# A change to a kernel

A Trainium2 kernel in Tile for eight cores. Each change is traced through the code before it is run; then its result is given, and at the end why.

## The inputs

From the reference program:

~~~python
kernel_name = 'mk_decoder_postln_d1_seqx_r4_25ef60'
~~~

The reference program's inputs, by name, type and shape, before any split over the cores:

~~~text
x: bfloat16 [32, 256, 256]
ctx_1024: bfloat16 [32, 256, 256]
L0_attn_W_in: bfloat16 [1024, 256]
L0_attn_b_in: bfloat16 [1024]
L0_attn_conv_w: bfloat16 [512, 1, 3]
L0_attn_conv_b: bfloat16 [512]
L0_attn_W_x: bfloat16 [96, 512]
L0_attn_W_dt: bfloat16 [512, 64]
L0_attn_b_dt: bfloat16 [512]
L0_attn_A_log: bfloat16 [512, 16]
L0_attn_W_out: bfloat16 [256, 512]
L0_attn_b_out: bfloat16 [256]
L0_xattn_w_q: bfloat16 [256, 256]
L0_xattn_b_q: bfloat16 [256]
L0_xattn_w_k: bfloat16 [256, 256]
L0_xattn_b_k: bfloat16 [256]
L0_xattn_w_v: bfloat16 [256, 256]
L0_xattn_b_v: bfloat16 [256]
L0_xattn_w_o: bfloat16 [256, 256]
L0_xattn_b_o: bfloat16 [256]
L0_ffn_w1: bfloat16 [8, 256, 704]
L0_ffn_w3: bfloat16 [8, 256, 704]
L0_ffn_w2: bfloat16 [8, 704, 256]
~~~

## The kernel

This version passes the check below.

~~~python
import numpy as np
import ml_dtypes
import concourse.bass as bass
from concourse import mybir
from concourse.replica_groups import PhysicalAddress, get_dma_mask_from_physical, logical_to_physical_core_id
F32 = mybir.dt.float32
BF = mybir.dt.bfloat16
F16 = mybir.dt.float16
AF = mybir.ActivationFunctionType
OP = mybir.AluOpType
AX = mybir.AxisListType
PSUM = bass.MemoryType.PSUM
NBLK = 8
NMAC = 4
NST = 16
def input_shard_spec():
    ax = ("core_a", "core_b", "hbm")
    return {"x": (ax, None, None), "ctx_1024": (ax, None, None)}
def _constants():
    ident = np.eye(128, dtype=np.float32)
    ones0 = np.zeros((128, 512), np.float32)
    ones0[0] = 1.0
    cm = np.zeros((128, 2, 128), np.float32)
    cm[0:4] = 1.0
    for j in range(3):
        for t in range(8):
            for c in range(16):
                if t - 2 + j < 0 and c % 4 == 0:
                    cm[j, 0, t * 16 + c] = 0.0
    i2 = np.zeros((128, 2, 256), np.float32)
    for k in range(2):
        i2[:, k, k * 128:(k + 1) * 128] = 2.0 * ident
    allc = np.concatenate([ident, ones0, cm.reshape(128, -1), i2.reshape(128, -1)], axis=1)
    return allc.astype(ml_dtypes.bfloat16)
def kernel(tc, ins, outs):
    nc = tc.nc
    V, S, G, T, SP = nc.vector, nc.scalar, nc.gpsimd, nc.tensor, nc.sync
    out = outs[0]
    const_np = _constants()
    NCC = const_np.shape[1]
    ctab = nc.inline_tensor(const_np, name="ctab")
    gb = nc.dram_tensor("gb", [NMAC, 8, 128, 512], BF)
    bcd = nc.dram_tensor("bcd", [NBLK, 2, 32, 64], BF)
    from contextlib import ExitStack
    with ExitStack() as es:
        def pool(name, bufs=1, **kw):
            return es.enter_context(tc.tile_pool(name=name, bufs=bufs, **kw))
        P1 = pool("persist")
        big = pool("big", 2, space=PSUM)
        yps = pool("yps", 1, space=PSUM)
        mmp = pool("mmp", 3, space=PSUM)
        def mm():
            return mmp.tile([128, 512], F32, name="mm")
        FE = pool("fe", 8)
        FE2 = pool("fe2", 2)
        AB = pool("ab", 2)
        BCp = pool("bc", 2)
        cst = P1.tile([128, NCC], BF, name="cst")
        SP.dma_start(out=cst[:], in_=ctab[:])
        ident = cst[:, 0:128]
        E0 = cst[:, 128:640]
        cmask = cst[:, 640:896].rearrange("p (a b) -> p a b", a=2)
        I2 = cst[:, 896:1408].rearrange("p (a b) -> p a b", a=2)
        xr = P1.tile([128, NMAC, 2, 256], BF, name="xr")
        xflat = ins["x"][:, :, :].flatten_outer_dims()
        xv = xflat.rearrange("(bp c m t) k -> m bp c t k", bp=2, c=8, m=NMAC)
        for m in (0, 3, 1, 2):
            for bp in range(2):
                (SP if bp == 0 else S).dma_start(out=xr[:, m, bp, :], in_=xv[m, bp])
        xT = P1.tile([128, 2, 66, 16], BF, name="xT")
        wcT = P1.tile([128, 3, 2, 512], BF, name="wcT")
        wrT = P1.tile([128, 2, 512], BF, name="wrT")
        wbT = P1.tile([128, 8, 128], BF, name="wbT")
        wxT = P1.tile([128, 4, 96], BF, name="wxT")
        wdT = P1.tile([128, 4, 128], BF, name="wdT")
        woutT = P1.tile([128, 4, 256], BF, name="woutT")
        boutr = P1.tile([128, 256], BF, name="boutr")
        wqT = P1.tile([128, 3, 512], BF, name="wqT")
        woT = P1.tile([128, 2, 256], BF, name="woT")
        bor = P1.tile([128, 256], BF, name="bor")
        diagA = P1.tile([128, 4, NST, 128], BF, name="diagA")
        kT = P1.tile([128, 4, 1024], BF, name="kT")
        va = P1.tile([128, 8, 16, 17], BF, name="va")
        xp = P1.tile([128, NBLK, 128], BF, name="xp")
        mhalf = P1.tile([128, 2], F32, name="mhalf")
        eps = 1e-5
        mneg = P1.tile([128, 4, 128], BF, name="mneg")
        G.memset(mhalf[:], -0.5)
        G.memset(xp[96:128], 0.0)
        G.memset(xp[96:97], 1.0)
        G.memset(boutr[:], 0.0)
        G.memset(bor[:], 0.0)
        G.memset(wqT[:], 0.0)
        G.memset(xT[:, :, 0:2, :], 0.0)
        G.memset(va[:, :, :, 16:17], 1.0)
        G.memset(mneg[:], 0.0)
        SP.dma_start(out=boutr[0:1, :], in_=ins["L0_attn_b_out"][:].unsqueeze(0))
        SP.dma_start(out=bor[0:1, :], in_=ins["L0_xattn_b_o"][:].unsqueeze(0))
        ev_i = [0]
        def evac(out_, in_, mul=None, eng=None):
            ev_i[0] += 1
            e = eng or ("V" if ev_i[0] % 2 else "S")
            if e == "V":
                if mul is None:
                    V.tensor_copy(out=out_, in_=in_)
                else:
                    V.tensor_scalar(out=out_, in0=in_, scalar1=mul, scalar2=None, op0=OP.mult)
            else:
                S.activation(out=out_, in_=in_, func=AF.Copy, scale=1.0 if mul is None else mul)
        def mmb(n):
            t = mmp.tile([128, 8, 128], BF, name="mm")
            return t
        with tc.tile_pool(name="setup", bufs=1) as P2:
            def xtrans(m):
                for bp in range(2):
                    ps = mmb(2)
                    for k in range(2):
                        T.transpose(out=ps[:, k, :], in_=xr[:, m, bp, k * 128:(k + 1) * 128], identity=ident)
                    for k in range(2):
                        evac(xT[:, k, 2 + 16 * m:18 + 16 * m, bp * 8:bp * 8 + 8],
                             ps[:, k, :].rearrange("p (c t) -> p t c", c=8))
            win = P2.tile([128, 8, 256], BF, name="win")
            SP.dma_start(out=win[:, 0:4], in_=ins["L0_attn_W_in"][0:512, :].rearrange("(p a) k -> p a k", a=4))
            S.dma_start(out=win[:, 4:8], in_=ins["L0_attn_W_in"][512:1024, :].rearrange("(p a) k -> p a k", a=4))
            cw = P2.tile([128, 4, 3], BF, name="cw")
            SP.dma_start(out=cw[:], in_=ins["L0_attn_conv_w"][:, :, :].rearrange("(p a) o j -> p a (o j)", a=4))
            cb = P2.tile([128, 4], BF, name="cb")
            SP.dma_start(out=cb[:], in_=ins["L0_attn_conv_b"][:].rearrange("(p a) -> p a", a=4))
            bi = P2.tile([128, 2, 4], BF, name="bi")
            SP.dma_start(out=bi[:, 0], in_=ins["L0_attn_b_in"][0:512].rearrange("(p a) -> p a", a=4))
            SP.dma_start(out=bi[:, 1], in_=ins["L0_attn_b_in"][512:1024].rearrange("(p a) -> p a", a=4))
            wxn = P2.tile([96, 512], BF, name="wxn")
            S.dma_start(out=wxn[:], in_=ins["L0_attn_W_x"][:, :])
            wdn = P2.tile([128, 4, 128], BF, name="wdn")
            G.memset(wdn[:], 0.0)
            S.dma_start(out=wdn[:, :, 0:64], in_=ins["L0_attn_W_dt"][:, :].rearrange("(p a) r -> p a r", a=4))
            S.dma_start(out=wdn[:, :, 96:97], in_=ins["L0_attn_b_dt"][:].rearrange("(p a o) -> p a o", a=4, o=1))
            al = P2.tile([128, 4, NST], BF, name="al")
            S.dma_start(out=al[:], in_=ins["L0_attn_A_log"][:, :].rearrange("(p a) n -> p a n", a=4))
            xtrans(0)
            xtrans(3)
            for k in range(2):
                V.tensor_copy(
                    out=xT[:, k, 0:2, :].rearrange("p t (b c) -> p t b c", b=4)[:, :, :, 1:4],
                    in_=xT[:, k, 64:66, :].rearrange("p t (b c) -> p t b c", b=4)[:, :, :, 0:3])
            cwf = P2.tile([128, 4, 3], F32, name="cwf")
            V.tensor_copy(out=cwf[:], in_=cw[:])
            wj = P2.tile([128, 3, 4, 256], BF, name="wj")
            for j in range(3):
                for a in range(4):
                    V.tensor_scalar(out=wj[:, j, a, :], in0=win[:, a, :], scalar1=cwf[:, a, j:j + 1], scalar2=None, op0=OP.mult)
            wbn = P2.tile([128, 8, 128], BF, name="wbn")
            G.memset(wbn[:], 0.0)
            V.tensor_tensor(out=wbn[:, 0:4, 0:3], in0=cw[:], in1=bi[:, 0, :].unsqueeze(2).broadcast_to([128, 4, 3]), op=OP.mult)
            V.tensor_copy(out=wbn[:, 0:4, 3:4], in_=cb[:].unsqueeze(2))
            V.tensor_copy(out=wbn[:, 4:8, 3:4], in_=bi[:, 1, :].unsqueeze(2))
            for j in range(3):
                ps = mmb(8)
                for k in range(2):
                    for a in range(4):
                        T.transpose(out=ps[:, k * 4 + a, :], in_=wj[:, j, a, k * 128:(k + 1) * 128], identity=ident)
                evac(wcT[:, j].rearrange("p k (a c) -> p (k a) c", a=4), ps[:])
            ps = mmb(8)
            for a in range(8):
                T.transpose(out=ps[:, a, :], in_=wbn[:, a, :], identity=ident)
            evac(wbT[:], ps[:])
            ps = mmb(8)
            for k in range(2):
                for a in range(4):
                    T.transpose(out=ps[:, k * 4 + a, :], in_=win[:, 4 + a, k * 128:(k + 1) * 128], identity=ident)
            evac(wrT[:].rearrange("p k (a c) -> p (k a) c", a=4), ps[:])
            ps = mmb(8)
            for a in range(4):
                T.transpose(out=ps[:, a, 0:96], in_=wxn[:].rearrange("r (p a) -> r a p", a=4)[:, a, :], identity=ident[0:96, 0:96])
            V.tensor_scalar(out=wxT[:], in0=ps[:, 0:4, 0:96], scalar1=0.5, scalar2=None, op0=OP.mult)
            V.tensor_scalar(out=wxT[:, :, 64:80], in0=wxT[:, :, 64:80], scalar1=0.5, scalar2=None, op0=OP.mult)
            ps = mmb(8)
            for a in range(4):
                T.transpose(out=ps[:, a, :], in_=wdn[:, a, :], identity=ident)
            evac(wdT[:], ps[:, 0:4, :])
            ea = P2.tile([128, 4, NST], F32, name="ea")
            S.activation(out=ea[:], in_=al[:], func=AF.Exp)
            G.tensor_tensor(out=diagA[:].rearrange("p a n c -> p (a n) c"),
                            in0=ident.unsqueeze(1).broadcast_to([128, 64, 128]),
                            in1=ea[:].rearrange("p a n -> p (a n)").unsqueeze(2).broadcast_to([128, 64, 128]), op=OP.mult)
            xtrans(1)
            xtrans(2)
            won = P2.tile([128, 2, 512], BF, name="won")
            S.dma_start(out=won[:], in_=ins["L0_attn_W_out"][:, :].rearrange("(e p) d -> p e d", e=2))
            ps = mmb(8)
            for e in range(2):
                for a in range(4):
                    T.transpose(out=ps[:, a * 2 + e, :], in_=won[:, e, :].rearrange("e (p a) -> e a p", a=4)[:, a, :], identity=ident)
            evac(woutT[:].rearrange("p a (e c) -> p (a e) c", e=2), ps[:], mul=0.5)
            def load_qk(name, bname):
                w = P2.tile([128, 2, 384], BF, name="wn_" + name)
                G.memset(w[:, :, 256:384], 0.0)
                SP.dma_start(out=w[:, :, 0:256], in_=ins[name][:, :].rearrange("(e p) k -> p e k", e=2))
                SP.dma_start(out=w[:, :, 256:257], in_=ins[bname][:].rearrange("(e p o) -> p e o", e=2, o=1))
                return w
            def tr_qk(w, dst):
                ps = mmb(8)
                for k in range(3):
                    for e in range(2):
                        T.transpose(out=ps[:, k * 2 + e, :], in_=w[:, e, k * 128:(k + 1) * 128], identity=ident)
                for k in range(3):
                    evac(dst[:, k, :].rearrange("p (h i) -> p h i", i=32)[:, :, 0:16],
                         ps[:, 2 * k:2 * k + 2, :].rearrange("p e (h i) -> p (e h) i", i=16))
            wkT = P2.tile([128, 3, 512], BF, name="wkT")
            G.memset(wkT[:], 0.0)
            wn = load_qk("L0_xattn_w_k", "L0_xattn_b_k")
            tr_qk(wn, wkT)
            G.memset(wkT[0:1, 2, :].rearrange("p (h i) -> p h i", i=32)[:, :, 16:17], 1.0)
            wn = load_qk("L0_xattn_w_q", "L0_xattn_b_q")
            tr_qk(wn, wqT)
            wvn = P2.tile([128, 2, 256], BF, name="wvn")
            SP.dma_start(out=wvn[:], in_=ins["L0_xattn_w_v"][:, :].rearrange("(e p) k -> p e k", e=2))
            wonn = P2.tile([128, 2, 256], BF, name="wonn")
            SP.dma_start(out=wonn[:], in_=ins["L0_xattn_w_o"][:, :].rearrange("(e p) k -> p e k", e=2))
            wvT = P2.tile([128, 2, 256], BF, name="wvT")
            bvr = P2.tile([128, 256], BF, name="bvr")
            G.memset(bvr[:], 0.0)
            SP.dma_start(out=bvr[0:1, :], in_=ins["L0_xattn_b_v"][:].unsqueeze(0))
            ps = mmb(8)
            for q, w in enumerate((wvn, wonn)):
                for k in range(2):
                    for e in range(2):
                        T.transpose(out=ps[:, q * 4 + k * 2 + e, :], in_=w[:, e, k * 128:(k + 1) * 128], identity=ident)
            evac(wvT[:].rearrange("p k (e c) -> p (k e) c", e=2), ps[:, 0:4, :])
            evac(woT[:].rearrange("p k (e c) -> p (k e) c", e=2), ps[:, 4:8, :])
            ctxn = P2.tile([128, 8, 256], BF, name="ctxn")
            S.dma_start(out=ctxn[:], in_=ins["ctx_1024"][:, :, :].flatten_outer_dims().rearrange("(a p) k -> p a k", p=128))
            ctxT = P2.tile([128, 2, 1024], BF, name="ctxT")
            for a in range(0, 8, 4):
                ps = mmb(8)
                for i in range(4):
                    for k in range(2):
                        T.transpose(out=ps[:, k * 4 + i, :], in_=ctxn[:, a + i, k * 128:(k + 1) * 128], identity=ident)
                evac(ctxT[:, :, a * 128:(a + 4) * 128], ps[:].rearrange("p (k i) c -> p k (i c)", k=2))
            for g in range(4):
                for hh in range(2):
                    ps = mm()
                    for k in range(2):
                        T.matmul(ps[:], lhsT=wkT[:, k, g * 128:(g + 1) * 128], rhs=ctxT[:, k, hh * 512:(hh + 1) * 512], start=(k == 0), stop=False)
                    T.matmul(ps[:], lhsT=wkT[:, 2, g * 128:(g + 1) * 128], rhs=E0, start=False, stop=True)
                    evac(kT[:, g, hh * 512:(hh + 1) * 512], ps[:])
            for a in range(0, 8, 2):
                ps = mm()
                for i in range(2):
                    o = ps[:, i * 256:(i + 1) * 256]
                    for k in range(2):
                        T.matmul(o, lhsT=ctxT[:, k, (a + i) * 128:(a + i + 1) * 128], rhs=wvT[:, k, :], start=(k == 0), stop=False)
                    T.matmul(o, lhsT=E0[:, 0:128], rhs=bvr[:], start=False, stop=True)
                evac(va[:, a:a + 2, :, 0:16], ps[:].rearrange("p (a h i) -> p a h i", a=2, h=16))
        W = pool("work", 1)
        WS = pool("works", 1)
        FW = pool("ffw", 4)
        u2s, sr2s, dus, dels, bcs = {}, {}, {}, {}, {}
        def front(blocks):
            n = len(blocks)
            rl = {}
            eg = FE2.tile([128, n, 512], BF, name="eg", bufs=1)
            for i, j in enumerate(blocks):
                hp = mm()
                cmi = 0 if j == 0 else 1
                for a in range(4):
                    o = hp[:, a * 128:(a + 1) * 128]
                    T.matmul(o, lhsT=wbT[:, a, :], rhs=cmask[:, cmi, :], start=True, stop=False)
                    for tap in range(3):
                        for k in range(2):
                            T.matmul(o, lhsT=wcT[:, tap, k, a * 128:(a + 1) * 128],
                                     rhs=xT[:, k, 8 * j + tap:8 * j + tap + 8, :].rearrange("p t c -> p (t c)"),
                                     start=False, stop=(tap == 2 and k == 1))
                th = FE2.tile([128, 512], BF, name="th")
                S.activation(out=th[:], in_=hp[:], func=AF.Tanh, scale=0.5)
                u2 = FE.tile([128, 4, 128], BF, name="u2", bufs=7)
                V.scalar_tensor_tensor(out=u2[:].rearrange("p a c -> p (a c)"), in0=th[:], scalar=1.0, in1=hp[:], op0=OP.add, op1=OP.mult)
                rp = mm()
                for a in range(4):
                    o = rp[:, a * 128:(a + 1) * 128]
                    T.matmul(o, lhsT=wbT[:, 4 + a, :], rhs=cmask[:, 1, :], start=True, stop=False)
                    for k in range(2):
                        T.matmul(o, lhsT=wrT[:, k, a * 128:(a + 1) * 128],
                                 rhs=xT[:, k, 2 + 8 * j:10 + 8 * j, :].rearrange("p t c -> p (t c)"),
                                 start=False, stop=(k == 1))
                th = FE2.tile([128, 512], BF, name="th")
                S.activation(out=th[:], in_=rp[:], func=AF.Tanh, scale=0.5)
                sr2 = FE.tile([128, 4, 128], BF, name="sr2")
                V.scalar_tensor_tensor(out=sr2[:].rearrange("p a c -> p (a c)"), in0=th[:], scalar=1.0, in1=rp[:], op0=OP.add, op1=OP.mult)
                sr2s[j] = sr2
                pp = mm()
                for a in range(4):
                    T.matmul(pp[0:96, 0:128], lhsT=wxT[:, a, :], rhs=u2[:, a, :], start=(a == 0), stop=(a == 3))
                evac(xp[0:96, j, :], pp[0:96, 0:128], eng="S")
                for hf in range(2):
                    SP.dma_start(out=bcd[j, hf], in_=xp[64:96, j, hf * 64:(hf + 1) * 64])
                dp = mm()
                for a in range(4):
                    T.matmul(dp[:, a * 128:(a + 1) * 128], lhsT=wdT[:, a, :], rhs=xp[:, j, :], start=True, stop=True)
                ab = FE2.tile([128, 512], F32, name="abst", bufs=1)
                S.activation(out=ab[:], in_=dp[:], func=AF.Abs)
                rr = FE.tile([128, 512], BF, name="rr", bufs=7)
                V.tensor_scalar(out=rr[:], in0=dp[:], scalar1=0.0, scalar2=None, op0=OP.max)
                S.activation(out=eg[:, i, :], in_=ab[:], func=AF.Exp, scale=-1.0)
                u2s[j], rl[j] = u2, rr
            S.activation(out=eg[:], in_=eg[:], func=AF.Ln, bias=1.0)
            for i, j in enumerate(blocks):
                V.tensor_tensor(out=rl[j][:], in0=eg[:, i, :], in1=rl[j][:], op=OP.add)
                u2f = u2s[j][:].rearrange("p a c -> p (a c)")
                V.tensor_tensor(out=u2f, in0=rl[j][:], in1=u2f, op=OP.mult)
                dels[j], dus[j] = rl[j][:].rearrange("p (a c) -> p a c", a=4), u2s[j]
        hprev = [None]
        y2Ts = {}
        def mamba(jj):
            j, hf = jj // 2, jj % 2
            m = j // 2
            bc = BCp.tile([128, 32, 64], BF, name="bc")
            SP.dma_start(out=bc[:].rearrange("p a b -> p (a b)"),
                         in_=bcd[j, hf].rearrange("a b -> (a b)").partition_broadcast(128))
            at = AB.tile([128, 4, NST, 64], F16, name="at")
            bt = AB.tile([128, 4, NST, 64], BF, name="bt", bufs=3)
            de = dels[j][:, :, hf * 64:(hf + 1) * 64]
            du = dus[j][:, :, hf * 64:(hf + 1) * 64]
            for a in range(4):
                ps = big.tile([128, 2, 512], F32, name="big")
                for n in range(NST):
                    T.matmul(ps[:, n // 8, (n % 8) * 64:(n % 8 + 1) * 64], lhsT=diagA[:, a, n, :], rhs=de[:, a, :], start=True, stop=True)
                S.activation(out=at[:, a].rearrange("p n c -> p (n c)"), in_=ps[:].rearrange("p a b -> p (a b)"), func=AF.Exp, scale=-1.0)
            for a in range(4):
                G.tensor_tensor(out=bt[:, a], in0=du[:, a, :].unsqueeze(1).broadcast_to([128, NST, 64]), in1=bc[:, 0:16, :], op=OP.mult)
            for t in range(4):
                if t == 0:
                    if hprev[0] is None:
                        continue
                    hp = hprev[0][:, :, :, 48:64]
                else:
                    hp = bt[:, :, :, (t - 1) * 16:t * 16]
                tmp = W.tile([128, 4, NST, 16], BF, name="tmp")
                V.tensor_tensor(out=tmp[:], in0=at[:, :, :, t * 16:(t + 1) * 16], in1=hp, op=OP.mult)
                V.tensor_tensor(out=bt[:, :, :, t * 16:(t + 1) * 16], in0=tmp[:], in1=bt[:, :, :, t * 16:(t + 1) * 16], op=OP.add)
            hprev[0] = bt
            if jj % 4 == 0:
                y2Ts[m] = W.tile([128, 4, 256], BF, name="y2T")
            hc = at[:].bitcast(BF)
            yp = yps.tile([128, 4, 64], F32, name="yp")
            for ap in range(2):
                V.tensor_tensor(out=hc[:, 2 * ap:2 * ap + 2], in0=bt[:, 2 * ap:2 * ap + 2],
                                in1=bc[:, 16:32, :].unsqueeze(1).broadcast_to([128, 2, NST, 64]), op=OP.mult)
                for n in range(NST):
                    T.matmul(yp[:, 2 * ap:2 * ap + 2, :], lhsT=ident, rhs=hc[:, 2 * ap:2 * ap + 2, n, :], start=(n == 0), stop=(n == NST - 1))
            q = jj % 4
            dst = y2Ts[m][:].rearrange("p a (c t) -> p a t c", t=16)[:, :, q * 4:q * 4 + 4, :]
            sr = sr2s[j][:].rearrange("p a (t c) -> p a t c", c=16)[:, :, hf * 4:hf * 4 + 4, :]
            V.tensor_tensor(out=dst, in0=yp[:].rearrange("p a (t c) -> p a t c", c=16), in1=sr, op=OP.mult)
        def layernorm(ps, dst, epsv):
            st = W.tile([128, 2, 6], F32, name="st")
            mv = W.tile([128, 2, 2], F32, name="mv")
            rs = W.tile([128, 2], F32, name="rs")
            for i in range(2):
                V.bn_stats(out=st[:, i, :], in_=ps[:, i, :])
            for i in range(2):
                V.bn_aggr(out=mv[:, i, :], in_=st[:, i, :])
            G.tensor_scalar(out=rs[:], in0=mv[:, :, 1], scalar1=epsv, scalar2=None, op0=OP.add)
            G.tensor_tensor(out=rs[:], in0=rs[:], in1=mhalf[:], op=OP.pow)
            for i in range(2):
                V.tensor_scalar(out=dst[:, i, :], in0=ps[:, i, :], scalar1=mv[:, i, 0:1], scalar2=rs[:, i:i + 1], op0=OP.subtract, op1=OP.mult)
        def transpose_tok(src, dst, perm=False):
            ps = mmb(4)
            for i in range(2):
                for k in range(2):
                    T.transpose(out=ps[:, k * 2 + i, :], in_=src[:, i, k * 128:(k + 1) * 128], identity=ident)
            if perm:
                for k in range(2):
                    for i in range(2):
                        evac(dst[:, k, :].rearrange("p (c b t) -> p b c t", c=4, b=4)[:, 2 * i:2 * i + 2],
                             ps[:, k * 2 + i, :].rearrange("p (b c t) -> p b c t", b=2, c=4))
            else:
                evac(dst[:].rearrange("p k (i c) -> p (k i) c", i=2), ps[:, 0:4, :])
        def true_max(qT):
            for bp in range(2):
                mx = WS.tile([128, 4, 4], F32, name="mx")
                for sp in range(2):
                    for gp in range(2):
                        ps = big.tile([128, 2, 512], F32, name="big")
                        for g2 in range(2):
                            for b2 in range(2):
                                for s2 in range(2):
                                    s, g, b = sp * 2 + s2, gp * 2 + g2, bp * 2 + b2
                                    T.matmul(ps[64 * b2:64 * b2 + 64, s2, g2 * 256:(g2 + 1) * 256],
                                             lhsT=qT[32 * s:32 * s + 32, g, b * 64:b * 64 + 64],
                                             rhs=kT[32 * s:32 * s + 32, g, b * 256:(b + 1) * 256], start=True, stop=True)
                        V.tensor_reduce(out=mx[:, gp * 2:gp * 2 + 2, sp * 2:sp * 2 + 2].rearrange("p g s -> p s g"),
                                        in_=ps[:].rearrange("p s (g k) -> p s g k", g=2), axis=AX.X, op=OP.max)
                V.tensor_scalar(out=mneg[:].rearrange("p g (s i) -> p g s i", i=32)[:, :, :, 16], in0=mx[:], scalar1=-1.0, scalar2=None, op0=OP.mult)
                pt = mm()
                for g in range(4):
                    T.matmul(pt[:, g * 128:(g + 1) * 128], lhsT=mneg[:, g, :], rhs=ident, start=True, stop=True)
                qs = qT[:, :, bp * 128:(bp + 1) * 128]
                V.tensor_tensor(out=qs, in0=pt[:].rearrange("p (g c) -> p g c", g=4), in1=qs, op=OP.add)
        ffw = {}
        def load_experts(par):
            for c in range(4):
                e = 2 * c + par
                w1 = FW.tile([128, 2, 768], BF, name="w1")
                w3 = FW.tile([128, 2, 768], BF, name="w3")
                w2 = FW.tile([128, 6, 256], BF, name="w2")
                G.memset(w1[:, :, 704:768], 0.0)
                G.memset(w3[:, :, 704:768], 0.0)
                G.memset(w2[64:128, 5, :], 0.0)
                SP.dma_start(out=w1[:, :, 0:704], in_=ins["L0_ffn_w1"][e].rearrange("(k p) f -> p k f", k=2))
                SP.dma_start(out=w3[:, :, 0:704], in_=ins["L0_ffn_w3"][e].rearrange("(k p) f -> p k f", k=2))
                SP.dma_start(out=w2[:, 0:5, :], in_=ins["L0_ffn_w2"][e][0:640, :].rearrange("(f p) d -> p f d", p=128))
                SP.dma_start(out=w2[0:64, 5, :], in_=ins["L0_ffn_w2"][e][640:704, :])
                ffw[e] = (w1, w3, w2)
        def post(m):
            par = m // 2
            y2T = y2Ts[m]
            ps = mm()
            psv = ps[:].rearrange("p (i c) -> p i c", i=2)
            for bp in range(2):
                T.matmul(psv[:, bp], lhsT=ident, rhs=xr[:, m, bp, :], start=True, stop=False)
                T.matmul(psv[:, bp], lhsT=E0[:, 0:128], rhs=boutr[:], start=False, stop=False)
                for a in range(4):
                    T.matmul(psv[:, bp], lhsT=y2T[:, a, bp * 128:(bp + 1) * 128], rhs=woutT[:, a, :], start=False, stop=(a == 3))
            x1 = W.tile([128, 2, 256], BF, name="x1")
            layernorm(psv, x1, eps)
            x1T = W.tile([128, 2, 256], BF, name="x1T")
            transpose_tok(x1, x1T)
            qp = big.tile([128, 2, 512], F32, name="big")
            qpv = qp[:].rearrange("p a (g c) -> p (a g) c", g=2)
            for g in range(4):
                for k in range(2):
                    T.matmul(qpv[:, g], lhsT=wqT[:, k, g * 128:(g + 1) * 128], rhs=x1T[:, k, :], start=(k == 0), stop=False)
                T.matmul(qpv[:, g], lhsT=wqT[:, 2, g * 128:(g + 1) * 128], rhs=E0[:, 0:256], start=False, stop=True)
            qT = W.tile([128, 4, 256], BF, name="qT")
            S.activation(out=qT[:].rearrange("p g c -> p (g c)"), in_=qp[:].rearrange("p a c -> p (a c)"), func=AF.Copy)
            true_max(qT)
            o = W.tile([128, 2, 256], BF, name="o")
            for bp in range(2):
                Ps = []
                for b2 in range(2):
                    b = bp * 2 + b2
                    Pt = WS.tile([128, 2, 2, 4, 2, 64], BF, name="Pt", bufs=2)
                    for sp in range(2):
                        ps = big.tile([128, 2, 512], F32, name="big")
                        for g in range(4):
                            for kt in range(2):
                                for s2 in range(2):
                                    s = sp * 2 + s2
                                    T.matmul(ps[:, s2, (g * 2 + kt) * 64:(g * 2 + kt + 1) * 64],
                                             lhsT=kT[32 * s:32 * s + 32, g, b * 256 + kt * 128:b * 256 + (kt + 1) * 128],
                                             rhs=qT[32 * s:32 * s + 32, g, b * 64:b * 64 + 64], start=True, stop=True)
                        S.activation(out=Pt[:, sp].rearrange("p s g k c -> p (s g k c)"), in_=ps[:].rearrange("p a c -> p (a c)"), func=AF.Exp, scale=0.25)
                    Ps.append(Pt)
                pv = mm()
                pvv = pv[:, 0:272].rearrange("p (h i) -> p h i", i=17)
                for h in range(16):
                    g, s = h // 4, h % 4
                    for kt in range(2):
                        for b2 in range(2):
                            T.matmul(pvv[64 * b2:64 * b2 + 64, h, :], lhsT=Ps[b2][:, s // 2, s % 2, g, kt, :],
                                     rhs=va[:, (bp * 2 + b2) * 2 + kt, h, :], start=(kt == 0), stop=(kt == 1))
                rec = W.tile([128, 16], F32, name="rec")
                V.reciprocal(out=rec[:], in_=pvv[:, :, 16])
                V.tensor_tensor(out=o[:, bp, :].rearrange("p (h i) -> p h i", i=16), in0=pvv[:, :, 0:16],
                                in1=rec[:].unsqueeze(2).broadcast_to([128, 16, 16]), op=OP.mult)
            oT = W.tile([128, 2, 256], BF, name="oT")
            transpose_tok(o, oT)
            ps = mm()
            psv = ps[:].rearrange("p (i c) -> p i c", i=2)
            for bp in range(2):
                T.matmul(psv[:, bp], lhsT=ident, rhs=x1[:, bp, :], start=True, stop=False)
                T.matmul(psv[:, bp], lhsT=E0[:, 0:128], rhs=bor[:], start=False, stop=False)
                for k in range(2):
                    T.matmul(psv[:, bp], lhsT=oT[:, k, bp * 128:(bp + 1) * 128], rhs=woT[:, k, :], start=False, stop=(k == 1))
            x2 = W.tile([128, 2, 256], BF, name="x2")
            layernorm(psv, x2, eps)
            x2T = W.tile([128, 2, 256], BF, name="x2T")
            transpose_tok(x2, x2T, perm=True)
            x2Tv = x2T[:].rearrange("p k (c f) -> p k c f", c=4)
            fo = mm()
            fov = fo[:].rearrange("p (i c) -> p i c", i=2)
            for cp in range(2):
                hs = []
                for c2 in range(2):
                    c = cp * 2 + c2
                    w1, w3, w2 = ffw[2 * c + par]
                    gu = big.tile([128, 2, 512], F32, name="big")
                    for wi, w in enumerate((w1, w3)):
                        for f in range(6):
                            for k in range(2):
                                T.matmul(gu[:, wi, f * 64:(f + 1) * 64], lhsT=w[:, k, f * 128:(f + 1) * 128], rhs=x2Tv[:, k, c], start=(k == 0), stop=(k == 1))
                    th = W.tile([128, 384], BF, name="fth")
                    S.activation(out=th[:], in_=gu[:, 0, 0:384], func=AF.Tanh, scale=0.5)
                    sg = W.tile([128, 384], BF, name="fsg")
                    V.scalar_tensor_tensor(out=sg[:], in0=th[:], scalar=1.0, in1=gu[:, 0, 0:384], op0=OP.add, op1=OP.mult)
                    hh = W.tile([128, 6, 64], BF, name="fh", bufs=4)
                    V.tensor_tensor(out=hh[:].rearrange("p f c -> p (f c)"), in0=sg[:], in1=gu[:, 1, 0:384], op=OP.mult)
                    hs.append((c, hh, w2))
                for i in range(8):
                    for c2 in range(2):
                        c, hh, w2 = hs[c2]
                        oo = fov[64 * c2:64 * c2 + 64, cp, :]
                        if i < 2:
                            T.matmul(oo, lhsT=x2Tv[:, i, c], rhs=I2[:, i, :], start=(i == 0), stop=False)
                        else:
                            T.matmul(oo, lhsT=hh[:, i - 2, :], rhs=w2[:, i - 2, :], start=False, stop=(i == 7))
            fin = W.tile([128, 2, 256], BF, name="fin")
            layernorm(fov, fin, 4 * eps)
            send(m, fin)
        def send(m, fin):
            src = fin[:].rearrange("p a b -> p (a b)")
            total = None
            for arm in tc.SwitchCoreId([mybir.EngineType.Pool, mybir.EngineType.SP], n=128):
                rank = arm.logical % 8
                dst = PhysicalAddress.from_phys(logical_to_physical_core_id(arm.logical - rank))
                mask = get_dma_mask_from_physical(arm.pa.phys, dst.phys)
                cc.remote_dma(gb[m, rank], src, remote_sem=cc.sems[m], pid=dst.pnc, routing_id=dst.rid, dma_engine_mask=mask)
                if rank == 0:
                    n = 0
                    for r in range(8):
                        sp = logical_to_physical_core_id(arm.logical + r)
                        n += bin(get_dma_mask_from_physical(sp, dst.phys)).count("1")
                    cc.wait_inc(cc.sems[m], n, acquire=[gb[m]])
                    ov = out[:, :, :].rearrange("(r b) (c mm t) k -> mm c r b t k", b=4, c=4, mm=NMAC)
                    gv = gb[m].rearrange("r (c2 b t) (cp k) -> cp c2 r b t k", c2=2, b=4, cp=2)
                    for cp in range(2):
                        for c2 in range(2):
                            for r in range(8):
                                SP.dma_start(out=ov[m, cp * 2 + c2, r], in_=gv[cp, c2, r])
        cc = es.enter_context(tc.collective(replica_groups=[list(range(8))], shared_outs=[gb[:]], sems=4))
        front([0])
        load_experts(0)
        front([1, 2, 3])
        for jj in range(2 * NBLK):
            mamba(jj)
            if jj == 3:
                front([4, 5, 6, 7])
            if jj % 4 == 3 and jj > 4:
                post(jj // 4 - 1)
            if jj == 11:
                load_experts(1)
        post(3)
~~~

## The check

Each version is built for the chip and then run in the instruction-level simulator with its race detector on. The run must end, and the outputs must be finite and agree with the reference within bounds. A version can fail by a data race, a semaphore race, a deadlock, NaN or inf, wrong values, a read of memory that it has not written, or a refusal by the build. The simulator fills memory that was never written with NaN and refuses most reads of bytes that still belong to an earlier tile. Tile gives a tile its slot at its first write; tiles of one tag take their slots in the order in which the code first writes them, while other ready work may be reordered; a deadlock over slots is found when the kernel is built.

## Change 1, to the kernel above

~~~diff
--- before.py
+++ after.py
@@ -39,7 +39,7 @@
     const_np = _constants()
     NCC = const_np.shape[1]
     ctab = nc.inline_tensor(const_np, name="ctab")
-    gb = nc.dram_tensor("gb", [NMAC, 8, 128, 512], BF)
+    gb = nc.dram_tensor("gb", [NMAC, 2, 2, 8, 64, 256], BF)
     bcd = nc.dram_tensor("bcd", [NBLK, 2, 32, 64], BF)
     from contextlib import ExitStack
     with ExitStack() as es:
@@ -292,8 +292,7 @@
                 for a in range(4):
                     T.matmul(pp[0:96, 0:128], lhsT=wxT[:, a, :], rhs=u2[:, a, :], start=(a == 0), stop=(a == 3))
                 evac(xp[0:96, j, :], pp[0:96, 0:128], eng="S")
-                for hf in range(2):
-                    SP.dma_start(out=bcd[j, hf], in_=xp[64:96, j, hf * 64:(hf + 1) * 64])
+                SP.dma_start(out=bcd[j].rearrange("h r c -> r h c"), in_=xp[64:96, j, :].rearrange("r (h c) -> r h c", h=2))
                 dp = mm()
                 for a in range(4):
                     T.matmul(dp[:, a * 128:(a + 1) * 128], lhsT=wdT[:, a, :], rhs=xp[:, j, :], start=True, stop=True)
@@ -329,15 +328,18 @@
             for a in range(4):
                 G.tensor_tensor(out=bt[:, a], in0=du[:, a, :].unsqueeze(1).broadcast_to([128, NST, 64]), in1=bc[:, 0:16, :], op=OP.mult)
             for t in range(4):
-                if t == 0:
-                    if hprev[0] is None:
-                        continue
-                    hp = hprev[0][:, :, :, 48:64]
-                else:
-                    hp = bt[:, :, :, (t - 1) * 16:t * 16]
-                tmp = W.tile([128, 4, NST, 16], BF, name="tmp")
-                V.tensor_tensor(out=tmp[:], in0=at[:, :, :, t * 16:(t + 1) * 16], in1=hp, op=OP.mult)
-                V.tensor_tensor(out=bt[:, :, :, t * 16:(t + 1) * 16], in0=tmp[:], in1=bt[:, :, :, t * 16:(t + 1) * 16], op=OP.add)
+                if t == 0 and hprev[0] is None:
+                    continue
+                hp = hprev[0][:, :, :, 48:64] if t == 0 else bt[:, :, :, (t - 1) * 16:t * 16]
+                tmps = []
+                for ap in range(2):
+                    sl = slice(2 * ap, 2 * ap + 2)
+                    tmp = W.tile([128, 2, NST, 16], BF, name="tmp", bufs=3)
+                    V.tensor_tensor(out=tmp[:], in0=at[:, sl, :, t * 16:(t + 1) * 16], in1=hp[:, sl], op=OP.mult)
+                    tmps.append(tmp)
+                for ap in range(2):
+                    sl = slice(2 * ap, 2 * ap + 2)
+                    V.tensor_tensor(out=bt[:, sl, :, t * 16:(t + 1) * 16], in0=tmps[ap][:], in1=bt[:, sl, :, t * 16:(t + 1) * 16], op=OP.add)
             hprev[0] = bt
             if jj % 4 == 0:
                 y2Ts[m] = W.tile([128, 4, 256], BF, name="y2T")
@@ -360,10 +362,13 @@
                 V.bn_stats(out=st[:, i, :], in_=ps[:, i, :])
             for i in range(2):
                 V.bn_aggr(out=mv[:, i, :], in_=st[:, i, :])
-            G.tensor_scalar(out=rs[:], in0=mv[:, :, 1], scalar1=epsv, scalar2=None, op0=OP.add)
-            G.tensor_tensor(out=rs[:], in0=rs[:], in1=mhalf[:], op=OP.pow)
+            nm = W.tile([128, 2], F32, name="nm")
+            with tc.high_priority():
+                G.tensor_scalar(out=rs[:], in0=mv[:, :, 1], scalar1=epsv, scalar2=None, op0=OP.add)
+                G.tensor_tensor(out=rs[:], in0=rs[:], in1=mhalf[:], op=OP.pow)
+                G.scalar_tensor_tensor(out=nm[:], in0=mv[:, :, 0], scalar=-1.0, in1=rs[:], op0=OP.mult, op1=OP.mult)
             for i in range(2):
-                V.tensor_scalar(out=dst[:, i, :], in0=ps[:, i, :], scalar1=mv[:, i, 0:1], scalar2=rs[:, i:i + 1], op0=OP.subtract, op1=OP.mult)
+                S.activation(out=dst[:, i, :], in_=ps[:, i, :], func=AF.Identity, scale=rs[:, i:i + 1], bias=nm[:, i:i + 1])
         def transpose_tok(src, dst, perm=False):
             ps = mmb(4)
             for i in range(2):
@@ -507,27 +512,26 @@
                             T.matmul(oo, lhsT=hh[:, i - 2, :], rhs=w2[:, i - 2, :], start=False, stop=(i == 7))
             fin = W.tile([128, 2, 256], BF, name="fin")
             layernorm(fov, fin, 4 * eps)
-            send(m, fin)
-        def send(m, fin):
-            src = fin[:].rearrange("p a b -> p (a b)")
-            total = None
-            for arm in tc.SwitchCoreId([mybir.EngineType.Pool, mybir.EngineType.SP], n=128):
+            send(m, 0, fin)
+            send(m, 1, fin)
+        def send(m, cp, fin):
+            src = fin[:, cp, :]
+            for arm in tc.SwitchCoreId([mybir.EngineType.Pool], n=128):
                 rank = arm.logical % 8
                 dst = PhysicalAddress.from_phys(logical_to_physical_core_id(arm.logical - rank))
                 mask = get_dma_mask_from_physical(arm.pa.phys, dst.phys)
-                cc.remote_dma(gb[m, rank], src, remote_sem=cc.sems[m], pid=dst.pnc, routing_id=dst.rid, dma_engine_mask=mask)
-                if rank == 0:
+                cc.remote_dma(gb[m, cp, :, rank], src, remote_sem=cc.sems[m], pid=dst.pnc, routing_id=dst.rid, dma_engine_mask=mask)
+        def receive(m):
+            for arm in tc.SwitchCoreId([mybir.EngineType.Pool, mybir.EngineType.SP], n=128):
+                if arm.logical % 8 == 0:
                     n = 0
                     for r in range(8):
                         sp = logical_to_physical_core_id(arm.logical + r)
-                        n += bin(get_dma_mask_from_physical(sp, dst.phys)).count("1")
+                        n += 2 * bin(get_dma_mask_from_physical(sp, arm.pa.phys)).count("1")
                     cc.wait_inc(cc.sems[m], n, acquire=[gb[m]])
-                    ov = out[:, :, :].rearrange("(r b) (c mm t) k -> mm c r b t k", b=4, c=4, mm=NMAC)
-                    gv = gb[m].rearrange("r (c2 b t) (cp k) -> cp c2 r b t k", c2=2, b=4, cp=2)
-                    for cp in range(2):
-                        for c2 in range(2):
-                            for r in range(8):
-                                SP.dma_start(out=ov[m, cp * 2 + c2, r], in_=gv[cp, c2, r])
+                    ov = out[:, :, :].rearrange("rb (c mm t) k -> mm c rb (t k)", c=4, mm=NMAC)
+                    gv = gb[m].rearrange("cp c2 r (b t) k -> (cp c2) (r b) (t k)", t=16)
+                    SP.dma_start(out=ov[m], in_=gv)
         cc = es.enter_context(tc.collective(replica_groups=[list(range(8))], shared_outs=[gb[:]], sems=4))
         front([0])
         load_experts(0)
@@ -538,6 +542,10 @@
                 front([4, 5, 6, 7])
             if jj % 4 == 3 and jj > 4:
                 post(jj // 4 - 1)
+                if jj > 8:
+                    receive(jj // 4 - 2)
             if jj == 11:
                 load_experts(1)
         post(3)
+        receive(2)
+        receive(3)
~~~

### Trace

1. Hunks in order.
- `gb` becomes `[NMAC, 2, 2, 8, 64, 256]`, indexed m, cp, c2, rank, row, column.
- The two `bcd[j, hf]` stores become one DMA.
- The `mamba` recurrence is split into halves over `sl`, with tag `tmp` at half size and `bufs=3`.
- `layernorm` gains `nm`, a Pool `scalar_tensor_tensor`, a `tc.high_priority()` region, and ScalarE normalization in place of VectorE.
- `send` is split per cp, with a Pool-only switch.
- `receive` is new, with a doubled count and one output DMA. The calls to it are delayed.

2. The `gb` layout. Old: partition p = c2·64 + b·16 + t, column = cp·256 + k. New send: `src = fin[:, cp, :]` is [128,256], and the target `gb[m, cp, :, rank]` is [2,64,256], with c2 stride 8·64·256 = 131072 and row stride 256. Both have 32768 elements. Walking the source in partition order gives p = 0..63 to c2 = 0 and 64..127 to c2 = 1, which agrees with `fov[64 * c2:64 * c2 + 64, cp, :]`. All 4·2·2·8·64·256 cells have one writer each.

3. Can a [128,256] source go to a [2,64,256] target? The kernel's own `xr[:, m, bp, :]` load is [128,256] from `xv[m, bp]`, which is [8,16,256], so unequal ranks do occur in plain DMAs. The Trainium skill warns against an SBUF-side pattern whose later dims step partitions; here the SBUF side is written as one partition dim, and the split is on the DRAM side. How `cc.remote_dma` reconciles them is not printed, so this remains a small residue.

4. Does the target's outer dim of 2 change the number of increments? The Trainium skill's DMA page says the engine count follows the slowest dims, but that the completion total is made up in full (SWDGE posts from all 16 engines). For the remote form, the passing count is the popcount of the mask, and the mask passed is still the whole mask. The body of `remote_dma` is left out; nothing printed ties its increments to the shape.

5. Semaphore arithmetic. Each core sends twice on `cc.sems[m]`: `send(m, 0, fin)` and `send(m, 1, fin)`. If the masks have w_r bits, the arrivals are 2·Σw_r over r = 0..7. The wait is `n += 2 * bin(...).count("1")`, the same sum. For rank 0 the old `dst.phys` was the physical id of `arm.logical - 0`, thus `arm.pa.phys`. Could a partial set satisfy the wait? The wait needs every increment, so no subset reaches n. Each m has its own one of four semaphores and is received once: `receive(0)` at jj = 11, `receive(1)` at jj = 15, `receive(2)` and `receive(3)` at the tail.

6. Circular waits between cores? At jj = 7, `post(0)` sends; at jj = 11, `post(1)` sends and then rank 0 waits on sems[0]; at jj = 15, `post(2)` and then sems[1]; last come `post(3)`, sems[2], sems[3]. Ranks 1..7 have an empty arm in `receive` and do not wait there on rank 0. Rank 0's own send(m) stands before its wait in the code. `load_experts(1)` follows `receive(0)` on SP; the others' send(0) does not need it. No cycle.

7. Does the Pool-only switch in `send` miss an engine? Its body holds only the remote DMA; the SP instruction was the output copy, now under `receive`, whose switch still lists Pool and SP. The printed lines do not show which engine carries the remote DMA; Pool is the only candidate left in that arm.

8. The output copy. `ov[m]` is [4,32,4096]: c stride 64·256, rb stride 256·256, (t k) contiguous. In `gv`, (cp c2) merges since 2·131072 is the cp stride; (r b) merges since 4·4096 = 16384 is the r stride; t, k are contiguous. Shape [4,32,4096]. First trip c = 0, rb = 0; middle c = 2 is cp 1, c2 0, matching `c = cp * 2 + c2`; last c = 3, rb = 31 is r 7, b 3. Values land as before. Each descriptor run is long, and the copy is well below the HWDGE descriptor limit.

9. The `bcd` store. Out `h r c -> r h c` is [32,2,64]; in is `xp[64:96, j, :]` split to [32,2,64], partition first, with later steps inside the row. Element (r,h,c) goes to bcd[j,h,r,c], as the two stores did. The reader is `bcd[j, hf]`, still the same tensor.

10. The recurrence. For jj = 0, t = 0 it continues. At t = 1: both multiplies read `bt[:, sl, :, 0:16]` into tmp slots 0 and 1, and two adds write columns 16..31. At t = 2 the first half takes slot 2, the second needs slot 0, which the first add of t = 1 frees, earlier in VectorE order. For jj = 1, t = 0, `hprev[0]` is the previous `bt`, columns 48..63; `bt` has 3 buffers. Does the half-0 multiply at t+1 see its add? Its operand overlaps that add's output, so Tile orders it. Shapes are [128,2,16,16] on all operands.

11. Space. The `work` pool grows by 1024 bytes for `tmp` (3·1024 against 2048) plus `nm`. A rough total is persist 62344, fe 22528, fe2 8192, ab 40960, bc 8192, ffw 36864, work 19088, works 8256: 206424 bytes against about 212,800. About 6 KiB is left, beyond small-tile padding.

12. Layernorm. nm = (mean·−1)·rs, then Identity gives ps·rs − mean·rs, equal to the old result. `nm` is fp32 [128,2], written by Pool before ScalarE reads it. Pool operands are `mv`, `rs`, `nm`, all SBUF, so no PSUM rule is broken. Whether Pool accepts `scalar_tensor_tensor`, the Trainium skill does not say. ScalarE reads PSUM and takes [128,1] scale and bias; it says identity-type functions sit in every table set. Both `bn_stats` reads precede it through mv, so the same-bank reads by two engines are ordered.

13. Could `tc.high_priority()` strand a single-buffer tag? Pool's add needs mv; the earlier `rs` and `nm` are released by ScalarE activations needing only `ps`, `rs`, `nm` and the `dst` slot. The `x1` slot depends on the previous post's residual matmul, which sits earlier in the code; the `fin` slot depends on the previous sends on Pool. Those sends need a finished `fin`. First writes per tag keep code order, so no loop is visible.

14. Weighing. No fault follows from the printed lines. The riskiest new access is the remote write to strided `gb[m, cp, :, rank]`, read by the single output copy; `cc.wait_inc(cc.sems[m], n, acquire=[gb[m]])` with the doubled n closes it. What remains is builder acceptance of the Pool operation and of the unequal remote shapes. The forecast is that it passes.

Verdict before the run: it passes the check (chance of passing: 77 in 100).

### Result

The version was refused by the build.

~~~text
ValueError: I-2214: Engine Pool is invalid for TensorScalarPtr instruction. Must be DVE. A scalar_tensor_tensor runs only on the Vector engine (DVE), and the compiler refuses the program. Use nc.vector.scalar_tensor_tensor
~~~

## Trying a fix

The message says that a `scalar_tensor_tensor`, built as `TensorScalarPtr`, runs only on DVE and was issued on Pool. Step 12 of the trace raised exactly this as an open point but did not settle it. The line is `G.scalar_tensor_tensor(out=nm[:], ...)`, which change 1 adds to `layernorm`; it is the only call of that operation on `G`, as the ones in `front` and `post` use `V`. A repair can supply `nm` as minus mean times `rs` from an engine that takes the operation. Issuing the same line on `V` does that in one instruction, and leaves the ScalarE normalization and the two other Pool instructions as the change wants them.

~~~diff
--- before.py
+++ after.py
@@ -367,5 +367,5 @@
                 G.tensor_scalar(out=rs[:], in0=mv[:, :, 1], scalar1=epsv, scalar2=None, op0=OP.add)
                 G.tensor_tensor(out=rs[:], in0=rs[:], in1=mhalf[:], op=OP.pow)
-                G.scalar_tensor_tensor(out=nm[:], in0=mv[:, :, 0], scalar=-1.0, in1=rs[:], op0=OP.mult, op1=OP.mult)
+                V.scalar_tensor_tensor(out=nm[:], in0=mv[:, :, 0], scalar=-1.0, in1=rs[:], op0=OP.mult, op1=OP.mult)
             for i in range(2):
                 S.activation(out=dst[:, i, :], in_=ps[:, i, :], func=AF.Identity, scale=rs[:, i:i + 1], bias=nm[:, i:i + 1])
~~~

The operation now stands on the engine that the message names. Its operands are fp32 [128,2] in SBUF and start at partition 0. Tile orders it after the Pool write of `rs` and before the ScalarE reads of `nm`. No tile or count changes, so space and semaphore totals stay. The risk that remains is a second fault hidden by the refusal, chiefly the [128,256] source sent to a [2,64,256] target by `cc.remote_dma`. Chance of passing: 80 in 100.

The patched version passed the check.

The run confirms that the engine was the fault and that no second one was hidden: the unequal remote shapes and the doubled count passed with it, though the patched version was not run on a chip. The patch cures the fault for the check. It gives up only that `nm` is computed on Pool, so `rs` now crosses from Pool to the Vector engine, which computes `nm` for ScalarE. No other printed line needs mending.

## Why change 1 failed

The rule that decides the case is that `scalar_tensor_tensor` is an instruction of the Vector engine alone, whatever its operands, shapes and order. It comes from the build's message. Before the change these lines were safe because `layernorm` gave Pool only `tensor_scalar` and `tensor_tensor`, and the normalization, a `tensor_scalar` on `V`, needed no `nm`.

On a chip. The build refuses this version, so no program exists and nothing reaches a chip.

The trace in hindsight. Step 12 met the faulty line and left open whether Pool accepts the operation. Step 14 then listed "builder acceptance of the Pool operation" as what remains while forecasting a pass, so an open question weighed too little. Step 12 tested only the memory of the operands, not whether the engine has the instruction. The printed code gave a warning: every `scalar_tensor_tensor` of the passing kernel is on `V`, while the compute instructions on `G` are `memset`, `tensor_tensor` and `tensor_scalar`. That pattern points to the risk without proving the rule.

Step 6 was also wrong in mechanism: it has rank 0 stop at its waits in code order. `cc.wait_inc` by default holds no engine; later accesses to `gb[m]` on that core wait. Its conclusion of no cycle agrees with the patched version, which passed.

To carry over. When a change puts an instruction kind on an engine that has not issued it in the passing kernel, check that the engine supports that instruction, apart from operand memory and shape; `scalar_tensor_tensor` belongs on `nc.vector`, never on `nc.gpsimd`.
